# A change to a kernel

A Trainium2 kernel in Tile for eight cores. Each change is traced through the code before it is run; then its result is given, and at the end why.

## The inputs

From the reference program:

~~~python
kernel_name = 'mk_decoder_postln_d1_seqx_r8_24f122'
~~~

The reference program's inputs, by name, type and shape, before any split over the cores:

~~~text
x: bfloat16 [16, 128, 256]
ctx_512: bfloat16 [16, 128, 64]
L0_attn_Wqkv_w: bfloat16 [288, 256]
L0_attn_Wqkv_b: bfloat16 [288]
L0_attn_out_w: bfloat16 [256, 256]
L0_attn_out_b: bfloat16 [256]
L0_ffn_gate_w: bfloat16 [256, 8]
L0_ffn_base_gate_up: bfloat16 [256, 1024]
L0_ffn_base_down: bfloat16 [512, 256]
L0_ffn_expert_gate_up: bfloat16 [8, 256, 1024]
L0_ffn_expert_down: bfloat16 [8, 512, 256]
~~~

## The kernel

This version passes the check below.

~~~python
import concourse.bass as bass
import concourse.tile as tile
from concourse import mybir
from concourse.masks import make_identity
from concourse.kernels.custom_comms.mesh import tile_mesh_allgather_device
F32 = mybir.dt.float32
I32 = mybir.dt.int32
BF = mybir.dt.bfloat16
ALU = mybir.AluOpType
ACTF = mybir.ActivationFunctionType
AX = mybir.AxisListType
LIM = 1.0e25
def input_shard_spec():
    sh = ("core_a", "core_b", "hbm")
    return {"x": (sh, None, None), "ctx_512": (sh, None, None)}
def kernel(tc, ins, outs):
    nc = tc.nc
    x, ctx = ins["x"], ins["ctx_512"]
    Wqkv, bqkv = ins["L0_attn_Wqkv_w"], ins["L0_attn_Wqkv_b"]
    Wo, bo = ins["L0_attn_out_w"], ins["L0_attn_out_b"]
    gw = ins["L0_ffn_gate_w"]
    bgu, bdn = ins["L0_ffn_base_gate_up"], ins["L0_ffn_base_down"]
    egu, edn = ins["L0_ffn_expert_gate_up"], ins["L0_ffn_expert_down"]
    out = outs[0]
    NB = 2
    with (
        tc.sbuf_pool(name="const", bufs=1) as cp,
        tc.sbuf_pool(name="wt", bufs=1) as wp,
        tc.sbuf_pool(name="work", bufs=2) as sp,
        tc.sbuf_pool(name="pp", bufs=8) as ppool,
        tc.sbuf_pool(name="hp", bufs=3) as hp,
        tc.sbuf_pool(name="sgp", bufs=5) as sgp,
        tc.psum_pool(name="psm", bufs=2) as psm,
        tc.psum_pool(name="psya", bufs=1) as psya,
        tc.psum_pool(name="psyb", bufs=1) as psyb,
        tc.psum_pool(name="psx", bufs=2) as px,
    ):
        ybanks = [psya, psyb]
        wps = {}
        def bank(name):
            return px.tile([128, 4, 128], F32, name=name)
        def misc(shape, dt):
            return psm.tile(shape, dt, name="m")
        def ybank(b, shape):
            return ybanks[b].tile(shape, F32, name="y" + "ab"[b])
        wz = cp.tile([128, 224], BF, name="wz")
        nc.vector.memset(wz[:], 0.0)
        def warm(n, where="yb"):
            if where not in wps:
                wps[where] = psm.tile([128, 224], F32, name="m") if where == "m" else ybanks["ya yb".split().index(where)].tile([128, 224], F32, name=where)
            for _ in range(n):
                nc.tensor.matmul(wps[where][:], lhsT=wz[:, 0:128], rhs=wz[:], start=True, stop=True, skip_group_check=True)
            if where != "yb":
                del wps[where]
        xb = cp.tile([128, NB, 256], BF, name="xb")
        nc.scalar.dma_start(out=xb[:, 0, :], in_=x[0])
        wq_s = cp.tile([128, 2, 256], BF, name="wq_s")
        nc.sync.dma_start(out=wq_s[:], in_=Wqkv[0:256, :].rearrange("(c p) d -> p c d", p=128))
        wkv_s = cp.tile([32, 256], BF, name="wkv_s")
        nc.sync.dma_start(out=wkv_s[:], in_=Wqkv[256:288, :])
        nc.sync.dma_start(out=xb[:, 1, :], in_=x[1])
        ident = cp.tile([128, 128], BF, name="ident")
        make_identity(nc, ident[:])
        brow = cp.tile([128, 288], BF, name="brow")
        borow = cp.tile([128, 256], BF, name="borow")
        nc.vector.memset(brow[:], 0.0)
        nc.vector.memset(borow[:], 0.0)
        nc.scalar.dma_start(out=brow[0:1, :], in_=bqkv.rearrange("(o e) -> o e", o=1))
        cb_s = cp.tile([128, NB, 64], BF, name="cb_s")
        nc.sync.dma_start(out=cb_s[:], in_=ctx.rearrange("b p d -> p b d"))
        wo_s = cp.tile([128, 2, 256], BF, name="wo_s")
        nc.sync.dma_start(out=wo_s[:], in_=Wo.rearrange("(c p) d -> p c d", p=128))
        gw_s = cp.tile([128, 2, 8], BF, name="gw_s")
        nc.sync.dma_start(out=gw_s[:], in_=gw.rearrange("(c p) e -> p c e", p=128))
        nc.sync.dma_start(out=borow[0:1, :], in_=bo.rearrange("(o e) -> o e", o=1))
        gus, dns = [], []
        for e in range(9):
            g = wp.tile([128, 2, 1024], BF, name=f"gu{e}")
            d = wp.tile([128, 4, 256], BF, name=f"dn{e}")
            gs = bgu if e == 0 else egu[e - 1]
            ds = bdn if e == 0 else edn[e - 1]
            nc.sync.dma_start(out=g[:], in_=gs.rearrange("(c p) n -> p c n", p=128))
            nc.sync.dma_start(out=d[:], in_=ds.rearrange("(c p) n -> p c n", p=128))
            gus.append(g)
            dns.append(d)
        WkP = cp.tile([128, 2, 2, 128], BF, name="WkP")
        nc.vector.memset(WkP[:], 0.0)
        bkP = cp.tile([128, 2, 128], BF, name="bkP")
        nc.vector.memset(bkP[:], 0.0)
        onesr = cp.tile([128, 128], BF, name="onesr")
        nc.vector.memset(onesr[:], 0.0)
        nc.vector.memset(onesr[0:1, :], 1.0)
        cpads = []
        for b in range(NB):
            cpad = cp.tile([128, 2, 4, 128], BF, name=f"cpad{b}")
            nc.vector.memset(cpad[:], 0.0)
            cpads.append(cpad)
        vA = cp.tile([128, NB, 17], BF, name="vA")
        nc.vector.memset(vA[:], 1.0)
        vX = []
        for b in range(NB):
            v_ = cp.tile([128, 8, 9], BF, name=f"vX{b}")
            nc.vector.memset(v_[:], 1.0)
            vX.append(v_)
        mhalf = cp.tile([128, 1], F32, name="mhalf")
        nc.gpsimd.memset(mhalf[:], -0.5)
        epsc = cp.tile([128, 1], F32, name="epsc")
        nc.gpsimd.memset(epsc[:], 1e-5)
        NEG = -1.0e30
        mk = cp.tile([128, 2, 128], BF, name="mk")
        nc.gpsimd.memset(mk[:, 1, :], 0.0)
        nc.gpsimd.affine_select(out=mk[:, 1, :], in_=mk[:, 1, :], pattern=[[1, 128]],
                                compare_op=ALU.is_ge, fill=NEG, base=0, channel_multiplier=-1)
        mk01 = cp.tile([128, 128], BF, name="mk01")
        nc.gpsimd.memset(mk01[:], 1.0)
        nc.gpsimd.affine_select(out=mk01[:], in_=mk01[:], pattern=[[1, 128]],
                                compare_op=ALU.is_ge, fill=0.0, base=0, channel_multiplier=-1)
        for gi in range(2):
            nc.gpsimd.tensor_copy(
                out=bkP[:, gi, :].rearrange("p (j r) -> p j r", j=4)[:, :, gi * 16:gi * 16 + 16],
                in_=brow[:, 256:272].unsqueeze(1).to_broadcast([128, 4, 16]))
        for b in range(NB):
            for gi in range(4):
                nc.gpsimd.tensor_copy(
                    out=cpads[b][:, :, gi, :].rearrange("p c (j r) -> p c j r", j=4)[:, :, :, gi * 8:gi * 8 + 8],
                    in_=cb_s[:, b, :].rearrange("p (c j d) -> p c j d", c=2, j=4))
        for b in range(NB):
            nc.gpsimd.tensor_copy(out=vX[b][:, :, 0:8], in_=cb_s[:, b, :].rearrange("p (g d) -> p g d", g=8))
        pre = cp.tile([128, 1], F32, name="pre")
        onesf = cp.tile([128, 1], F32, name="onesf")
        nc.gpsimd.memset(onesf[:], 1.0)
        xT = cp.tile([128, 2, 256], BF, name="xT")
        WT = cp.tile([128, 2, 288], BF, name="WT")
        bT = cp.tile([128, 4], F32, name="bT")
        def prep_x(b):
            ps = misc([128, 2, 128], BF)
            for dc in range(2):
                nc.tensor.transpose(ps[:, dc, :], xb[:, b, dc * 128:(dc + 1) * 128], ident[:])
            nc.vector.tensor_copy(out=xT[:, :, b * 128:(b + 1) * 128], in_=ps[:])
        def prep_w():
            pw = []
            for dc in range(2):
                ps = px.tile([128, 288], BF, name="xf"[dc])
                for c in range(2):
                    nc.tensor.transpose(ps[:, c * 128:(c + 1) * 128], wq_s[:, c, dc * 128:(dc + 1) * 128], ident[:])
                pw.append(ps)
            yield
            for dc in range(2):
                ps = pw[dc]
                nc.tensor.transpose(ps[:, 256:288], wkv_s[:, dc * 128:(dc + 1) * 128], ident[0:32, 0:32])
                if dc == 0:
                    nc.scalar.copy(out=WT[:, 0, :], in_=ps[:])
                else:
                    nc.vector.tensor_copy(out=WT[:, 1, :], in_=ps[:])
            yield
            for gi in range(2):
                nc.vector.tensor_copy(
                    out=WkP[:, :, gi, :].rearrange("p c (j r) -> p c j r", j=4)[:, :, :, gi * 16:gi * 16 + 16],
                    in_=WT[:, :, 256:272].unsqueeze(2).to_broadcast([128, 2, 4, 16]))
        def prep_bias():
            ps = misc([128, 4], F32)
            for c in range(2):
                nc.tensor.matmul(ps[:, c:c + 1], lhsT=brow[:, c * 128:(c + 1) * 128], rhs=onesr[:, 0:1], start=True, stop=True)
            for gi in range(2):
                nc.tensor.matmul(ps[:, 2 + gi:3 + gi], lhsT=bkP[:, gi, :], rhs=onesr[:, 0:1], start=True, stop=True)
            nc.vector.tensor_copy(out=bT[:], in_=ps[:])
        qTs, kPs = [None] * NB, [None] * NB
        def project_q(b):
            tb = slice(b * 128, (b + 1) * 128)
            qT = qTs[b] = cp.tile([128, 2, 128], BF, name=f"qT{b}")
            ps = misc([128, 2, 128], F32)
            for c in range(2):
                for dc in range(2):
                    nc.tensor.matmul(ps[:, c, :], lhsT=WT[:, dc, c * 128:(c + 1) * 128], rhs=xT[:, dc, tb], start=(dc == 0), stop=(dc == 1))
            yield
            nc.vector.tensor_tensor(out=qT[:], in0=ps[:], in1=bT[:, 0:2].unsqueeze(2).to_broadcast([128, 2, 128]), op=ALU.add)
        def project_k(b):
            tb = slice(b * 128, (b + 1) * 128)
            kP = kPs[b] = cp.tile([128, 2, 128], BF, name=f"kP{b}")
            if b == 0:
                ps = [px.tile([128, 128], F32, name=n)[:] for n in "xf"]
            else:
                both = misc([128, 2, 128], F32)
                ps = [both[:, gi, :] for gi in range(2)]
            for gi in range(2):
                for dc in range(2):
                    nc.tensor.matmul(ps[gi], lhsT=WkP[:, dc, gi, :], rhs=xT[:, dc, tb], start=(dc == 0), stop=(dc == 1))
            yield
            nc.scalar.activation(out=kP[:, 0, :], in_=ps[0], func=ACTF.Identity, bias=bT[:, 2:3])
            if b == 0:
                nc.vector.tensor_scalar(out=kP[:, 1, :], in0=ps[1], scalar1=bT[:, 3:4], scalar2=None, op0=ALU.add)
            else:
                nc.scalar.activation(out=kP[:, 1, :], in_=ps[1], func=ACTF.Identity, bias=bT[:, 3:4])
        def values():
            ps = misc([128, NB, 16], F32)
            for b in range(NB):
                for dc in range(2):
                    nc.tensor.matmul(ps[:, b, :], lhsT=xT[:, dc, b * 128:(b + 1) * 128], rhs=WT[:, dc, 272:288], start=(dc == 0), stop=False)
                nc.tensor.matmul(ps[:, b, :], lhsT=onesr[:], rhs=brow[:, 272:288], start=False, stop=True)
            nc.vector.tensor_copy(out=vA[:, :, 0:16], in_=ps[:])
        mpads = [cp.tile([128, 128], BF, name=f"mpad{i}") for i in range(4)]
        sel1 = cp.tile([128, 4], F32, name="sel1")
        sel = cp.tile([128, 4, 128], BF, name="sel")
        def prep_max():
            nc.gpsimd.memset(mk[:, 0, :], 0.0)
            nc.gpsimd.affine_select(out=mk[:, 0, :], in_=mk[:, 0, :], pattern=[[-1, 128]],
                                    compare_op=ALU.is_ge, fill=NEG, base=0, channel_multiplier=1)
            for mp_ in mpads:
                nc.vector.memset(mp_[:], 0.0)
            nc.vector.tensor_reduce(out=sel1[:], in_=ident[:].rearrange("p (j r) -> p r j", j=4)[:, 0:4, :],
                                    axis=AX.X, op=ALU.add)
            nc.gpsimd.tensor_copy(out=sel[:], in_=sel1[:].unsqueeze(2).to_broadcast([128, 4, 128]))
        nblk = [0]
        def attn_block_max(qf, kf, scale, masked):
            mpad = mpads[nblk[0] % 4]
            nblk[0] += 1
            Ss = []
            for hf in range(2):
                tl = [bank("xf"[hf])[:] for _ in range(2)]
                if masked:
                    for jj in range(2):
                        nc.tensor.matmul(tl[jj], lhsT=ident[:],
                                         rhs=mk[:, 0, :].unsqueeze(1).to_broadcast([128, 4, 128]),
                                         start=True, stop=False, skip_group_check=True)
                for u in range(4):
                    for jj in range(2):
                        j = hf * 2 + jj
                        nc.tensor.matmul(tl[jj][:, u, :], lhsT=qf(j, u), rhs=kf(j, u), start=not masked, stop=True,
                                         skip_group_check=True)
                for jj in range(2):
                    j = hf * 2 + jj
                    nc.vector.tensor_reduce(out=mpad[:, 32 * j:32 * j + 4], in_=tl[jj], axis=AX.X, op=ALU.max, negate=True)
            P = []
            for hf in range(2):
                mps = misc([128, 128], BF)
                hs = slice(64 * hf, 64 * hf + 64)
                nc.tensor.transpose(mps[hs, :], mpad[:, hs], ident[:])
                mT = sp.tile([128, 128], BF, name=f"mT{hf}")
                nc.vector.tensor_copy(out=mT[hs, :], in_=mps[hs, :])
                tl = [bank("xf"[hf])[:] for _ in range(2)]
                if masked:
                    for jj in range(2):
                        nc.tensor.matmul(tl[jj], lhsT=ident[:],
                                         rhs=mk[:, 1, :].unsqueeze(1).to_broadcast([128, 4, 128]),
                                         start=True, stop=False, skip_group_check=True)
                for u in range(4):
                    for jj in range(2):
                        j = hf * 2 + jj
                        nc.tensor.matmul(tl[jj][:, u, :], lhsT=kf(j, u), rhs=qf(j, u), start=(not masked and u == 0), stop=False,
                                         skip_group_check=True)
                for u in range(4):
                    for jj in range(2):
                        j = hf * 2 + jj
                        nc.tensor.matmul(tl[jj][:, u, :], lhsT=sel[32 * j:32 * j + 32, u, :],
                                         rhs=mT[32 * j:32 * j + 32, :], start=False, stop=True,
                                         skip_group_check=True)
                for jj in range(2):
                    pt = ppool.tile([128, 4, 128], BF, name="P")
                    nc.scalar.activation(out=pt[:], in_=tl[jj], func=ACTF.Exp, scale=scale)
                    P.append(pt)
            return P
        def scores_half(hf, items, scale, mask=None):
            tl = [bank("xf"[hf])[:] for _ in range(2)]
            if mask == "pe":
                for jj in range(2):
                    nc.tensor.matmul(tl[jj], lhsT=ident[:], rhs=mk[:, 1, :].unsqueeze(1).to_broadcast([128, 4, 128]),
                                     start=True, stop=False, skip_group_check=True)
            for its in zip(items(2 * hf), items(2 * hf + 1)):
                for jj in range(2):
                    l, r, u0, n = its[jj]
                    nc.tensor.matmul(tl[jj][:, u0:u0 + n, :], lhsT=l, rhs=r, start=(mask != "pe"), stop=True, skip_group_check=True)
            P = []
            for jj in range(2):
                pt = ppool.tile([128, 4, 128], BF, name="P")
                nc.scalar.activation(out=pt[:], in_=tl[jj], func=ACTF.Exp, scale=scale)
                P.append(pt)
            return P
        def ln_agg(st, pool=True, center=None):
            mv = sp.tile([128, 2], F32, name="mv")
            nc.vector.bn_aggr(out=mv[:], in_=st)
            yield "ag"
            rs = sp.tile([128, 1], F32, name="rs")
            if pool:
                ve = sp.tile([128, 1], F32, name="ve")
                nc.vector.tensor_scalar_add(out=ve[:], in0=mv[:, 1:2], scalar1=1e-5)
                nc.gpsimd.tensor_tensor(out=rs[:], in0=ve[:], in1=mhalf[:], op=ALU.pow)
                yield "ve"
                if center is not None:
                    nc.vector.tensor_scalar(out=center[0], in0=center[1], scalar1=mv[:, 0:1], scalar2=None, op0=ALU.subtract)
            else:
                sd = sp.tile([128, 1], F32, name="sd")
                nc.scalar.activation(out=sd[:], in_=mv[:, 1:2], func=ACTF.Sqrt, bias=epsc[:])
                nc.vector.tensor_scalar(out=center[0], in0=center[1], scalar1=mv[:, 0:1], scalar2=None, op0=ALU.subtract)
                nc.vector.reciprocal(out=rs[:], in_=sd[:])
            return mv, rs
        def ln_stats(xp, pool=True, center=None):
            st = sp.tile([128, 6], F32, name="st")
            nc.vector.bn_stats(out=st[:], in_=xp)
            yield "bn"
            return (yield from ln_agg(st[:], pool, center))
        def result(g):
            while True:
                try:
                    next(g)
                except StopIteration as e:
                    return e.value
        RC = cp.tile([128, NB, 48], F32, name="RC")
        def check_all():
            hi = sp.tile([128, 96], F32, name="hi")
            ok = sp.tile([128, 96], F32, name="ok")
            okc = sp.tile([128, 1], F32, name="okc")
            rc = RC[:].rearrange("p b h -> p (b h)")
            nc.vector.tensor_scalar(out=hi[:], in0=rc, scalar1=LIM, scalar2=None, op0=ALU.is_le)
            nc.vector.scalar_tensor_tensor(out=ok[:], in0=rc, scalar=1.0 / LIM, in1=hi[:], op0=ALU.is_ge, op1=ALU.mult, accum_out=okc[:])
            ps = misc([1, 1], F32)
            nc.tensor.matmul(ps[:], lhsT=onesf[:, 0:1], rhs=okc[:], start=True, stop=True)
            cnt = cp.tile([1, 1], I32, name="cnt")
            nc.vector.tensor_copy(out=cnt[:], in_=ps[:])
            return cnt
        WoT = cp.tile([128, 2, 256], BF, name="WoT")
        x2Ts = [cp.tile([128, 2, 128], BF, name=f"x2T{b}") for b in range(NB)]
        xss = [cp.tile([128, 8, 2, 128], BF, name=f"xs{b}") for b in range(NB)]
        x2h = [cp.tile([128, 256], BF, name=f"x2h{b}") for b in range(NB)]
        x2l = [cp.tile([128, 256], BF, name=f"x2l{b}") for b in range(NB)]
        kX = [cp.tile([128, 2, 4, 128], BF, name=f"kX{b}") for b in range(NB)]
        def self_attn(b, safe):
            qT, kP = qTs[b], kPs[b]
            P = []
            if safe:
                def scores(hf, mask=None):
                    return scores_half(hf, lambda j: [
                        (kP[32 * j:32 * j + 32, gi, :], qT[32 * j:32 * j + 32, :, :], 2 * gi, 2) for gi in range(2)], 0.25, mask)
                def cut_off(pt):
                    nc.vector.tensor_tensor(out=pt[:], in0=pt[:], in1=mk01[:].unsqueeze(1).to_broadcast([128, 4, 128]), op=ALU.mult)
                P += scores(0, "pe" if b == 1 else None)
                yield "s1"
                P += scores(1)
                yield "s2"
                for j in range(2 * b, 4):
                    cut_off(P[j])
                    yield f"m{j}"
            else:
                P = attn_block_max(
                    lambda j, u: qT[32 * j:32 * j + 32, u % 2, :],
                    lambda j, u: kP[32 * j:32 * j + 32, u // 2, :], 0.25, True)
            pv = ybank(b, [128, 16, 17])
            for j in range(4):
                for u in range(4):
                    h = 8 * (u % 2) + 2 * j + u // 2
                    nc.tensor.matmul(pv[:, h, :], lhsT=P[j][:, u, :], rhs=vA[:, b, :], start=True, stop=True)
            yield "pv"
            rec = RC[:, b, 0:16]
            nc.vector.reciprocal(out=rec, in_=pv[:, :, 16])
            cx = sp.tile([128, 16, 16], BF, name="cx")
            nc.vector.tensor_tensor(out=cx[:], in0=pv[:, :, 0:16], in1=rec.unsqueeze(2).to_broadcast([128, 16, 16]), op=ALU.mult)
            yield "cx"
            ps = misc([128, 2, 128], BF)
            cxf = cx[:].rearrange("p h d -> p (h d)")
            for dc in range(2):
                nc.tensor.transpose(ps[:, dc, :], cxf[:, dc * 128:(dc + 1) * 128], ident[:])
            yield "t"
            cT = sp.tile([128, 2, 128], BF, name="cT")
            nc.vector.tensor_copy(out=cT[:], in_=ps[:])
            yield "ct"
            ao = ybank(b, [128, 256])
            nc.tensor.matmul(ao[:], lhsT=onesr[:], rhs=borow[:], start=True, stop=False)
            nc.tensor.matmul(ao[:], lhsT=ident[:], rhs=xb[:, b, :], start=False, stop=False)
            yield "rb"
            for dc in range(2):
                nc.tensor.matmul(ao[:], lhsT=cT[:, dc, :], rhs=WoT[:, dc, :], start=False, stop=(dc == 1))
            yield "ao"
            xm = sp.tile([128, 256], F32, name="xm")
            mv, rs = yield from ln_stats(ao[:], center=(xm[:], ao[:]))
            yield "st"
            x1b = sp.tile([128, 256], BF, name="x1b")
            nc.vector.tensor_scalar(out=x1b[:], in0=xm[:], scalar1=rs[:], scalar2=None, op0=ALU.mult)
            x1 = sp.tile([128, 256], F32, name="x1")
            nc.gpsimd.tensor_scalar(out=x1[:], in0=xm[:], scalar1=rs[:], scalar2=None, op0=ALU.mult)
            yield "x1"
            ps = misc([128, 2, 128], BF)
            for dc in range(2):
                nc.tensor.transpose(ps[:, dc, :], x1b[:, dc * 128:(dc + 1) * 128], ident[:])
            yield "xt"
            x1T = sp.tile([128, 2, 128], BF, name="x1T")
            nc.vector.tensor_copy(out=x1T[:], in_=ps[:])
            x1s[b] = (x1T, x1)
            yield "xc"
        def cross_attn(b, safe):
            x1T, x1 = x1s[b]
            pv = ybank(b, [128, 32, 9])
            xo = sp.tile([128, 256], F32, name="xo")
            xp = sp.tile([128, 256], F32, name="xp")
            st = sp.tile([128, 2, 6], F32, name="st2")
            def apply_v(c, P, js):
                for j in js:
                    for u in range(4):
                        g = 4 * c + j
                        nc.tensor.matmul(pv[:, 4 * g + u, :], lhsT=P[j][:, u, :], rhs=vX[b][:, g, :], start=True, stop=True)
            def finish(c):
                hs, cs = slice(16 * c, 16 * c + 16), slice(128 * c, 128 * c + 128)
                rec = RC[:, b, 16 + 16 * c:32 + 16 * c]
                nc.vector.reciprocal(out=rec, in_=pv[:, hs, 8])
                yield f"r{c}"
                nc.vector.tensor_tensor(out=xo[:, cs].rearrange("p (h d) -> p h d", h=16), in0=pv[:, hs, 0:8],
                                        in1=rec.unsqueeze(2).to_broadcast([128, 16, 8]), op=ALU.mult)
                yield f"o{c}"
                nc.vector.tensor_tensor(out=xp[:, cs], in0=xo[:, cs], in1=x1[:, cs], op=ALU.add)
                nc.vector.bn_stats(out=st[:, c, :], in_=xp[:, cs])
                yield f"f{c}"
            if safe:
                def scores(c, hf):
                    return scores_half(hf, lambda j: [
                        (kX[b][32 * j:32 * j + 32, c, u, :], x1T[32 * j:32 * j + 32, c, :], u, 1) for u in range(4)], 8.0 ** -0.5)
                P0 = scores(0, 0)
                yield "p1"
                P0 += scores(0, 1)
                yield "p2"
                apply_v(0, P0, (0, 1))
                yield "v1"
                P1 = scores(1, 0)
                yield "p3"
                P1 += scores(1, 1)
                yield "p4"
                apply_v(0, P0, (2, 3))
                yield "v2"
                if b == 0:
                    yield from finish(0)
                apply_v(1, P1, (0, 1))
                yield "v3"
                apply_v(1, P1, (2, 3))
                yield "v4"
                if b == 1:
                    yield from finish(0)
                yield from finish(1)
            else:
                for c in range(2):
                    P = attn_block_max(
                        lambda j, u: x1T[32 * j:32 * j + 32, c, :],
                        lambda j, u: kX[b][32 * j:32 * j + 32, c, u, :], 8.0 ** -0.5, False)
                    apply_v(c, P, range(4))
                    yield from finish(c)
            xm = sp.tile([128, 256], F32, name="xm2")
            mv, rs = yield from ln_agg(st[:], center=(xm[:], xp[:]))
            yield "ln"
            nc.vector.tensor_scalar(out=x2h[b][:], in0=xm[:], scalar1=rs[:], scalar2=None, op0=ALU.mult)
            yield "xh"
            ps = misc([128, 2, 128], BF)
            for dc in range(2):
                nc.tensor.transpose(ps[:, dc, :], x2h[b][:, dc * 128:(dc + 1) * 128], ident[:])
            nc.vector.scalar_tensor_tensor(out=x2l[b][:], in0=xm[:], scalar=rs[:], in1=x2h[b][:], op0=ALU.mult, op1=ALU.subtract)
            nc.vector.tensor_copy(out=x2Ts[b][:], in_=ps[:])
            if b == 0:
                nc.gpsimd.tensor_tensor(out=x2s[:], in0=x2h[b][:], in1=x2l[b][:], op=ALU.add)
            yield "x2T"
            ps = misc([128, 2, 128], BF)
            for dc in range(2):
                nc.tensor.transpose(ps[:, dc, :], x2l[b][:, dc * 128:(dc + 1) * 128], ident[:])
            yield "lt"
            x2lT = sp.tile([128, 2, 128], BF, name="x2lT")
            nc.vector.tensor_copy(out=x2lT[:], in_=ps[:])
            yield "x2lT"
            lg = misc([128, 8], F32)
            for dc in range(2):
                nc.tensor.matmul(lg[:], lhsT=x2Ts[b][:, dc, :], rhs=gw_s[:, dc, :], start=(dc == 0), stop=False)
            for dc in range(2):
                nc.tensor.matmul(lg[:], lhsT=x2lT[:, dc, :], rhs=gw_s[:, dc, :], start=False, stop=(dc == 1))
            yield "lg"
            m8 = sp.tile([128, 8], F32, name="m8")
            nc.vector.max(out=m8[:], in_=lg[:])
            mid = sp.tile([128, 1], F32, name="mid")
            nc.vector.tensor_scalar(out=mid[:], in0=m8[:, 0:1], scalar1=m8[:, 1:2], scalar2=-0.5, op0=ALU.add, op1=ALU.mult)
            top = sp.tile([128, 8], F32, name="top")
            nc.vector.tensor_scalar(out=top[:], in0=lg[:], scalar1=m8[:, 1:2], scalar2=0.5, op0=ALU.is_ge, op1=ALU.mult)
            yield "mid"
            wt = sp.tile([128, 8], F32, name="wt")
            nc.scalar.activation(out=wt[:], in_=lg[:], func=ACTF.Tanh, bias=mid[:])
            cmb = sp.tile([128, 8], BF, name="cmb")
            nc.vector.scalar_tensor_tensor(out=cmb[:], in0=wt[:], scalar=1.0, in1=top[:], op0=ALU.add, op1=ALU.mult)
            yield "cm"
            for hf in range(2):
                ps = misc([128, 4, 128], F32)
                for e in range(4):
                    ee = hf * 4 + e
                    nc.tensor.matmul(ps[:, e, :], lhsT=cmb[:, ee:ee + 1].to_broadcast([128, 128]), rhs=ident[:], start=True, stop=True)
                yield f"cb{hf}"
                cbT = sp.tile([128, 4, 128], BF, name="cbT")
                nc.scalar.copy(out=cbT[:], in_=ps[:])
                for e in range(4):
                    ee = hf * 4 + e
                    eng = nc.vector if ee < 3 else nc.gpsimd
                    eng.tensor_tensor(out=xss[b][:, ee, :, :], in0=x2Ts[b][:],
                                      in1=cbT[:, e, :].unsqueeze(1).to_broadcast([128, 2, 128]), op=ALU.mult)
                yield f"xs{hf}"
        x2s = cp.tile([128, 256], F32, name="x2s")
        x1s = {}
        def prep_wo():
            ps = misc([128, 2, 256], BF)
            for dc in range(2):
                for c in range(2):
                    nc.tensor.transpose(ps[:, dc, c * 128:(c + 1) * 128], wo_s[:, c, dc * 128:(dc + 1) * 128], ident[:])
            yield
            nc.vector.tensor_copy(out=WoT[:], in_=ps[:])
        def prep_ctx(b, c):
            ps = misc([128, 4, 128], BF)
            for i in range(4):
                nc.tensor.transpose(ps[:, i, :], cpads[b][:, c, i, :], ident[:])
            yield
            if b == 0:
                nc.scalar.copy(out=kX[b][:, c, :, :], in_=ps[:])
            else:
                nc.vector.tensor_copy(out=kX[b][:, c, :, :], in_=ps[:])
        mines = [cp.tile([128, 256], BF, name=f"mine{b}") for b in range(NB)]
        everys = [cp.tile([128, 8, 256], BF, name=f"every{b}") for b in range(NB)]
        def ffn(b):
            gs, us, ss, hs, y = {}, {}, {}, {}, []
            def tile(e, name):
                if b == 1 and e % 3 == 2:
                    return misc([128, 4, 128], F32)
                if b == 0 and e < 2:
                    return bank("xf"[e])
                return bank(name)
            def G(e):
                gs[e] = tile(e, "x")
                for ch in range(4):
                    for dc in range(2):
                        nc.tensor.matmul(gs[e][:, ch, :], lhsT=gus[e][:, dc, ch * 128:ch * 128 + 128], rhs=x2Ts[b][:, dc, :], start=(dc == 0), stop=(dc == 1))
            def U(e):
                us[e] = tile(e, "f")
                for ch in range(4):
                    co = 512 + ch * 128
                    for dc in range(2):
                        r = x2Ts[b][:, dc, :] if e == 0 else xss[b][:, e - 1, dc, :]
                        nc.tensor.matmul(us[e][:, ch, :], lhsT=gus[e][:, dc, co:co + 128], rhs=r, start=(dc == 0), stop=(dc == 1))
            def S(e):
                g = gs[e]
                sg = ss[e] = sgp.tile([128, 4, 128], F32, name="sg")
                nc.scalar.activation(out=sg[:], in_=g[:], func=ACTF.Silu)
            def H(e):
                h = hs[e] = hp.tile([128, 4, 128], BF, name="h")
                nc.vector.tensor_tensor(out=h[:], in0=us[e][:], in1=ss[e][:], op=ALU.mult)
            def D(e):
                if not y:
                    y.append(ybank(b, [128, 256]))
                for ch in range(4):
                    nc.tensor.matmul(y[0][:], lhsT=hs[e][:, ch, :], rhs=dns[e][:, ch, :], start=(e == 0 and ch == 0), stop=(e == 8 and ch == 3))
                if e == 7 and b == 1:
                    nc.tensor.matmul(y[0][:], lhsT=ident[:], rhs=x2h[b][:], start=False, stop=False)
                    nc.tensor.matmul(y[0][:], lhsT=ident[:], rhs=x2l[b][:], start=False, stop=False)
            def end():
                xm = sp.tile([128, 256], F32, name="xm3")
                z = y[0]
                if b == 0:
                    z = sp.tile([128, 256], F32, name="z")
                    nc.vector.tensor_tensor(out=z[:], in0=y[0][:], in1=x2s[:], op=ALU.add)
                mv, rs = result(ln_stats(z[:], pool=(b == 0), center=(xm[:], z[:])))
                (nc.gpsimd if b == 0 else nc.vector).tensor_scalar(out=mines[b][:], in0=xm[:], scalar1=rs[:], scalar2=None, op0=ALU.mult)
            return dict(G=G, U=U, S=S, H=H, D=D, end=end)
        def ffn_rest(f, done, ahead):
            def do(name, e):
                if 0 <= e < 9 and name + str(e) not in done:
                    f[name](e)
            for e in range(ahead):
                do("G", e)
                do("S", e)
            for e in range(9):
                do("G", e + ahead)
                do("S", e + ahead)
                do("U", e)
                do("H", e)
                if e < 7:
                    do("D", e - 1)
            for e in range(6, 9):
                do("D", e)
            f["end"]()
        def send(b):
            tile_mesh_allgather_device(tc, everys[b][:], mines[b][:], "R p f -> S p R f", replica_groups=[list(range(8))])
            nc.sync.dma_start(out=out.rearrange("(r b) p d -> b p r d", b=NB)[b], in_=everys[b][:])
        def send_parts(b):
            ev, mi = everys[b], mines[b]
            hs = [slice(0, 32), slice(32, 64), slice(64, 96), slice(96, 112), slice(112, 128)]
            with tc.collective(replica_groups=[list(range(8))], shared_outs=[ev[h, :, :] for h in hs], sems=5) as cc:
                inc = [cc.remote_dma_broadcast_einops(ev[h, :, :], mi[h, :], remote_sem=cc.sems[i], repeat="R p f -> S p R f")
                       for i, h in enumerate(hs)]
                for i, h in enumerate(hs):
                    cc.wait_inc(cc.sems[i], inc[i], acquire=[ev[h, :, :]])
            for i, h in enumerate(hs):
                (nc.sync, nc.scalar)[i % 2].dma_start(out=out.rearrange("(r b) p d -> b p r d", b=NB)[b, h], in_=ev[h, :, :])
        def chain(b, safe):
            yield from self_attn(b, safe)
            yield from cross_attn(b, safe)
        def run(g):
            for _ in g:
                pass
        def to(g, name=None):
            for at in g:
                if name is not None and at == name:
                    return
            assert name is None, name
        c0, c1, f0 = chain(0, True), chain(1, True), ffn(0)
        ET = mybir.EngineType
        with tc.manual_schedule(engines={ET.PE, ET.DVE, ET.Activation}):
            warm(11)
            pw = prep_w()
            next(pw)
            prep_x(0)
            next(pw)
            warm(3)
            to(pw)
            prep_bias()
            q0, k0, q1, k1 = project_q(0), project_k(0), project_q(1), project_k(1)
            to(q0)
            next(k0)
            to(k0)
            prep_x(1)
            warm(2)
            to(c0, "s1")
            values()
            to(c0, "s2")
            next(q1)
            warm(2)
            to(c0, "m0")
            to(q1)
            next(k1)
            to(c0, "m1")
            to(k1)
            wo = prep_wo()
            next(wo)
            warm(6)
            to(c0, "m3")
            to(wo)
            to(c0, "pv")
            to(c1, "s1")
            to(c1, "s2")
            to(c0, "cx")
            to(c0, "t")
            cx00 = prep_ctx(0, 0)
            next(cx00)
            to(c0, "ct")
            to(cx00)
            to(c0, "rb")
            to(c0, "ao")
            cx01 = prep_ctx(0, 1)
            to(cx01)
            warm(15)
            to(c0, "st")
            to(c1, "m2")
            to(c0, "x1")
            to(c1, "m3")
            to(c0, "xt")
            to(c1, "pv")
            warm(2, "ya")
            to(c0, "xc")
            to(c0, "p1")
            to(c0, "p2")
            to(c1, "cx")
            warm(3, "ya")
            to(c1, "t")
            to(c1, "ct")
            to(prep_ctx(1, 0))
            to(c1, "rb")
            to(c1, "ao")
            to(c0, "v1")
            to(c0, "p3")
            to(c1, "st")
            to(prep_ctx(1, 1))
            to(c0, "p4")
            to(c1, "x1")
            to(c0, "v2")
            warm(2, "m")
            to(c1, "xt")
            warm(4, "m")
            to(c0, "o0")
            to(c1, "xc")
            to(c0, "v3")
            to(c1, "p1")
            to(c0, "v4")
            to(c1, "p2")
            warm(4, "m")
            to(c0, "f1")
            to(c1, "v1")
            to(c1, "p3")
            warm(4, "m")
            to(c0, "ln")
            to(c1, "p4")
            to(c1, "v2")
            warm(2, "m")
            to(c0, "xh")
            nc.scalar.activation(out=pre[:], in_=mhalf[:], func=ACTF.Silu)
            to(c0, "x2T")
            to(c0, "lt")
            to(c0, "x2lT")
            f0["G"](0)
            to(c0, "lg")
            to(c0, "mid")
            to(c0, "cm")
            f0["U"](0)
            f0["G"](1)
            f0["S"](0)
            to(c1, "v3")
            to(c0, "cb0")
            f0["H"](0)
            to(c0, "xs0")
            f0["S"](1)
            to(c0, "cb1")
            to(c1, "v4")
            f0["G"](2)
            to(c1, "f0")
            to(c0, "xs1")
            f0["U"](1)
            f0["D"](0)
            f0["S"](2)
            f0["H"](1)
            to(c1, "f1")
        run(c1)
        cnt = check_all()
        nsafe = nc.values_load(cnt[0:1, 0:1], min_val=0, max_val=128 * 96)
        ffn_rest(f0, ("G0", "U0", "S0", "H0", "D0", "G1", "S1", "U1", "H1", "G2", "S2"), 2)
        with tc.If(nsafe < 128 * 96, preferred_fallthrough_block=False) as cmp:
            prep_max()
            for b in range(NB):
                run(chain(b, False))
            for b in range(NB):
                ffn_rest(ffn(b), (), 1)
        with cmp.Else():
            ffn_rest(ffn(1), (), 2)
        send(0)
        send_parts(1)
~~~

## The check

Each version is built for the chip and then run in the instruction-level simulator with its race detector on. The run must end, and the outputs must be finite and agree with the reference within bounds. A version can fail by a data race, a semaphore race, a deadlock, NaN or inf, wrong values, a read of memory that it has not written, or a refusal by the build. The simulator fills memory that was never written with NaN and refuses most reads of bytes that still belong to an earlier tile. Tile gives a tile its slot at its first write; tiles of one tag take their slots in the order in which the code first writes them, while other ready work may be reordered; a deadlock over slots is found when the kernel is built.

## Change 1, to the kernel above

~~~diff
--- before.py
+++ after.py
@@ -546,31 +546,33 @@
                 if e == 7 and b == 1:
                     nc.tensor.matmul(y[0][:], lhsT=ident[:], rhs=x2h[b][:], start=False, stop=False)
                     nc.tensor.matmul(y[0][:], lhsT=ident[:], rhs=x2l[b][:], start=False, stop=False)
+            def add():
+                if b == 0:
+                    z = sp.tile([128, 256], F32, name="z")
+                    nc.vector.tensor_tensor(out=z[:], in0=y[0][:], in1=x2s[:], op=ALU.add)
+                    y[0] = z
             def end():
                 xm = sp.tile([128, 256], F32, name="xm3")
                 z = y[0]
-                if b == 0:
-                    z = sp.tile([128, 256], F32, name="z")
-                    nc.vector.tensor_tensor(out=z[:], in0=y[0][:], in1=x2s[:], op=ALU.add)
                 mv, rs = result(ln_stats(z[:], pool=(b == 0), center=(xm[:], z[:])))
                 (nc.gpsimd if b == 0 else nc.vector).tensor_scalar(out=mines[b][:], in0=xm[:], scalar1=rs[:], scalar2=None, op0=ALU.mult)
-            return dict(G=G, U=U, S=S, H=H, D=D, end=end)
-        def ffn_rest(f, done, ahead):
-            def do(name, e):
-                if 0 <= e < 9 and name + str(e) not in done:
-                    f[name](e)
+            return dict(G=G, U=U, S=S, H=H, D=D, add=add, end=end)
+        def do(f, steps):
+            for s in steps.split():
+                f[s[0]](int(s[1:]))
+        def ffn_rest(f, ahead, other=None):
             for e in range(ahead):
-                do("G", e)
-                do("S", e)
+                do(f, f"G{e} S{e}")
             for e in range(9):
-                do("G", e + ahead)
-                do("S", e + ahead)
-                do("U", e)
-                do("H", e)
-                if e < 7:
-                    do("D", e - 1)
-            for e in range(6, 9):
-                do("D", e)
+                if e + ahead < 9:
+                    do(f, f"G{e + ahead} S{e + ahead}")
+                do(f, f"U{e} H{e}")
+                if 1 <= e < 7:
+                    do(f, f"D{e - 1}")
+                if e == 1 and other is not None:
+                    other()
+            do(f, "D6 D7 D8")
+            f["add"]()
             f["end"]()
         def send(b):
             tile_mesh_allgather_device(tc, everys[b][:], mines[b][:], "R p f -> S p R f", replica_groups=[list(range(8))])
@@ -711,17 +713,41 @@
             f0["S"](2)
             f0["H"](1)
             to(c1, "f1")
-        run(c1)
-        cnt = check_all()
+            do(f0, "G3 S3 U2")
+            to(c1, "ln")
+            do(f0, "H2 D1 G4 S4 U3")
+            to(c1, "xh")
+            do(f0, "H3 D2 G5 S5")
+            to(c1, "x2T")
+            do(f0, "U4")
+            to(c1, "lt")
+            do(f0, "H4 D3")
+            to(c1, "x2lT")
+            do(f0, "G6")
+            to(c1, "lg")
+            do(f0, "S6 U5")
+            to(c1, "mid")
+            do(f0, "H5 D4 G7")
+            to(c1, "cm")
+            do(f0, "S7 U6")
+            to(c1, "cb0")
+            cnt = check_all()
+            do(f0, "H6")
+            to(c1, "xs0")
+            do(f0, "D5 G8 S8")
+            to(c1, "cb1")
+            do(f0, "U7")
+            to(c1)
+            do(f0, "H7 D6 U8 H8 D7 D8")
+            f0["add"]()
         nsafe = nc.values_load(cnt[0:1, 0:1], min_val=0, max_val=128 * 96)
-        ffn_rest(f0, ("G0", "U0", "S0", "H0", "D0", "G1", "S1", "U1", "H1", "G2", "S2"), 2)
         with tc.If(nsafe < 128 * 96, preferred_fallthrough_block=False) as cmp:
             prep_max()
             for b in range(NB):
                 run(chain(b, False))
             for b in range(NB):
-                ffn_rest(ffn(b), (), 1)
+                ffn_rest(ffn(b), 1)
         with cmp.Else():
-            ffn_rest(ffn(1), (), 2)
+            ffn_rest(ffn(1), 2, f0["end"])
         send(0)
         send_parts(1)
~~~

### Trace

1. Hunk by hunk.
- Hunk 1a moves the residual add of `ffn(0)` into `add()`. It writes `z` (pool `sp`, tag "z", two slots) and sets `y[0] = z`.
- Hunk 1b replaces the inner `do` with a string-driven `do(f, steps)`. `ffn_rest` loses `done` and gains `other`, called at e == 1.
- Hunk 2a replaces `run(c1)` and the scheduled-elsewhere `ffn_rest(f0, ...)` by a hand interleaving inside `tc.manual_schedule`. It touches tags "x" and "f" (two banks each), "m" (two banks), "ya", "sg" (five slots) and "h" (three slots).
- Hunk 2b moves `check_all()` between c1's "cb0" and "xs0".
- Hunk 2c runs `f0["end"]` only in the Else block. The If block calls `ffn_rest(ffn(b), 1)`.

2. Is each step of `f0` run exactly once, counting those already there (G0, U0, G1, S0, H0, S1, G2, U1, D0, S2, H1)? The new strings give G3 to G8, S3 to S8, U2 to U8, H2 to H8 and D1 to D8. Each index from 0 to 8 appears once per letter. D0 carries `start=(e == 0 and ch == 0)` and D8 carries the stop; D1 to D8 stand in ascending order. The sum is complete.

3. Does the parser mishandle a step? `f[s[0]](int(s[1:]))` on "G3" calls `f["G"](3)`. "add" and "end" are called by key, not through `do`. The guard `if e + ahead < 9` replaces the old range test, and `1 <= e < 7` gives D0 to D5, followed by "D6 D7 D8". This is the old order.

4. Can the fixed order on PE, DVE and Activation deadlock over tag "x"? Its writes in order are G0, U0, G2, G3, and so on to G8, because `b == 0 and e < 2` puts G0 and U0 on "x".
- G2 needs G0 freed by S0, which is earlier. G3 needs U0 freed by H0, earlier.
- G4 needs S2 and G5 needs S3; both are earlier.
- G6 follows "H4 D3" and needs S4 from "H2 D1 G4 S4 U3".
- G7 needs S5. G8 needs S6, which ran in "S6 U5".
Every release lies earlier in the order.

5. The same for tag "f": G1, U1, U2, up to U8. U2 needs S1. U3 needs H1. U4 needs H2, from the second string. U5 needs H3, U6 needs H4, U7 needs H5. U8, in "H7 D6 U8 H8", needs H6, issued just after `check_all`. The first two "f" tiles also need c1's p4 Exps, which precede. No cycle is found.

6. Are "sg" and "h" deep enough? S5 needs H0, S6 H1, S7 H2 and S8 H3; all are earlier, H3 by a wide margin. For "h", H3 needs D0, H4 needs D1, H5 D2, H6 D3, H7 D4 and H8 D5. D5 stands in "D5 G8 S8", before "H7 D6 U8 H8". H3, after "D1", still has D0 behind it.

7. Tag "m", now with `check_all` in the middle. In order: A is c1's x2T transpose, B is "lt", C is `lg`, D is the cb0 tile, E is the [1, 1] count, F is the cb1 tile.
- C needs A's copy to `x2Ts`, issued at "x2T". D needs B's copy, issued at "x2lT".
- E is written while D is still unread, so it needs C. C's readers are `max`, the `top` op and the Tanh; the Tanh is issued in "cm", before `check_all`.
- F needs E or D. E's copy into `cnt` is on DVE in `check_all`; D's `scalar.copy` is in "xs0". Both precede "cb1".
`ffn(0)` takes no "m" tile, since that needs `b == 1`. This closes.

8. Does `check_all` read `RC` too soon? It reads all 96 columns. c0 writes its 48 by "f1". c1 writes columns 0 to 15 at "cx", 16 to 31 in `finish(0)` and 32 to 47 in `finish(1)`; `to(c1, "f1")` precedes the new strings. All columns are written, and nothing of c1 after "f1" writes `RC`.

9. Do the `to` names exist in that order? After "f1" c1 yields "ag", "ve", "ln", "xh", "x2T", "lt", "x2lT", "lg", "mid", "cm", "cb0", "xs0", "cb1", "xs1". `to(c1)` without a name exhausts it, so xs1's products for `xss[1]` 4 to 7 are written. c0 stopped at "xs1", its last yield, with nothing left undone.

10. Bank "ya": `y[0]` for `ffn(0)` is opened at D0 and read by `add()` on DVE after D8. The interleaved c1 work writes only "m" banks, so no other `first_mm` reaches this group's bank; the Trainium skill's PSUM page makes a shared bank × quadrant the hazard. `add()` has one PSUM input and one SBUF input, which VectorE allows. `x2s` was written by gpsimd at c0's "x2T".

11. Is `z` still valid when `f0["end"]` reads it in Else? Tag "z" has two slots. Tile 1 is written before the branch. The If block makes one more, from `ffn(0)`; `ffn(1)` makes none. The second slot serves it and tile 1 is not overwritten. How the builder records a release inside one branch is not printed; no later tile needs that slot.

12. Is `mines[0]` written on both paths before `send(0)`? Else: `other()` at e == 1 calls `end`, which writes `mines[0]` on gpsimd. If: `ffn(0)` with b = 0 runs `add` and `end`. `mines[1]` is likewise written only in the branches before `send_parts(1)`. Both paths define it.

13. In Else, does `end` collide with ffn(1)'s own `end`? "xm3" gets two tiles for two slots. "st", "mv" and "rs" rotate with readers that follow directly in the code. `end` for b = 0 uses no PSUM and no Sqrt, as `pool=(b == 0)`. For b = 1 `add()` does nothing and `z` is the PSUM bank, as before.

14. In the If block, chain(0) rewrites `x2s` and takes "ya" again. `add()` has already read both in the code before the branch, so these are tracked write-after-read dependencies. `mk[:, 0, :]` and `sel` still come from `prep_max()` there.

15. Are values altered? Gating, sums and normalisation keep their operands and dtypes; only the order differs. Tanh between Silu calls gives no wrong function, since the compiler places a load before each activation that needs one.

16. Weighing: no slot cycle, missing write or altered number is found. The riskiest new access is the read of `z` across the branch, closed by the two slots of tag "z" and the `add()` before `values_load`. The forecast is a pass, with small doubt about release bookkeeping in a branch.

Verdict before the run: it passes the check (chance of passing: 87 in 100).

### Result

The version passed the check.

## Why change 1 passed

A near version deadlocked:

~~~text
concourse.bass_interp.DeadlockException: Deadlock detected!
Tile ya_1235 (needed by I-1236, InstMatmult from kernel.py::350) is waiting for a slot of tag 'ya' (without tag= or offset=, a tile's tag is its name) of pool 'psya' (bufs=1); all of that tag's slots are held by ya_872.
If the tiles on a line above must be live at the same time, raise bufs= for their tag or give some of them another tag.
Core 0, ins I-1237, InstMatmult from kernel.py::350 deadlocked waiting for instruction I-1236, InstMatmult from kernel.py::350 to start in instruction I-1237
[cut]
~~~

From that version to this one:

~~~diff
--- before.py
+++ after.py
@@ -547,13 +547,15 @@
                     nc.tensor.matmul(y[0][:], lhsT=ident[:], rhs=x2h[b][:], start=False, stop=False)
                     nc.tensor.matmul(y[0][:], lhsT=ident[:], rhs=x2l[b][:], start=False, stop=False)
+            def add():
+                if b == 0:
+                    z = sp.tile([128, 256], F32, name="z")
+                    nc.vector.tensor_tensor(out=z[:], in0=y[0][:], in1=x2s[:], op=ALU.add)
+                    y[0] = z
             def end():
                 xm = sp.tile([128, 256], F32, name="xm3")
                 z = y[0]
-                if b == 0:
-                    z = sp.tile([128, 256], F32, name="z")
-                    nc.vector.tensor_tensor(out=z[:], in0=y[0][:], in1=x2s[:], op=ALU.add)
                 mv, rs = result(ln_stats(z[:], pool=(b == 0), center=(xm[:], z[:])))
                 (nc.gpsimd if b == 0 else nc.vector).tensor_scalar(out=mines[b][:], in0=xm[:], scalar1=rs[:], scalar2=None, op0=ALU.mult)
-            return dict(G=G, U=U, S=S, H=H, D=D, end=end)
+            return dict(G=G, U=U, S=S, H=H, D=D, add=add, end=end)
         def do(f, steps):
             for s in steps.split():
@@ -571,4 +573,5 @@
                     other()
             do(f, "D6 D7 D8")
+            f["add"]()
             f["end"]()
         def send(b):
@@ -737,4 +740,5 @@
             to(c1)
             do(f0, "H7 D6 U8 H8 D7 D8")
+            f0["add"]()
         nsafe = nc.values_load(cnt[0:1, 0:1], min_val=0, max_val=128 * 96)
         with tc.If(nsafe < 128 * 96, preferred_fallthrough_block=False) as cmp:
~~~

The place most likely to break is bank "ya", a single-slot tag (`tc.psum_pool(name="psya", bufs=1)`). `ffn(0)` opens its accumulator there at D0, before the branch. In the If arm, `chain(0, False)` needs the same slot for `pv = ybank(b, [128, 16, 17])`, a tile of tag "ya". The slot comes free only after the accumulator's last reader.

In the passing version that reader is `nc.vector.tensor_tensor(out=z[:], in0=y[0][:], in1=x2s[:], op=ALU.add)`, run by `f0["add"]()` before `values_load`. After it `y[0] = z`, so `f0["end"]`, handed to the Else arm as `other`, touches only SBUF.

In the near version the add sat inside `end()`, so the old accumulator was still read in the Else arm. Written before the If and read inside it, the accumulator kept its slot until the If ended, so the release lay behind code that had to take the slot first. The message says it: a tile of tag 'ya' needed by an InstMatmult waits while "all of that tag's slots are held by ya_872". The waiter's line, kernel.py::350, counts to the `pv` matmul in `self_attn`. The only "ya" tile written there before the branch is the first of its tag, so the waiter is the If arm's `pv`. The last "ya" tile before it is `ffn(0)`'s accumulator, which is therefore ya_872.

The deciding rule comes from the message and the code: one slot, bufs=1, must be released before its next tile's first write.

On a chip. No chip run of this version is shown, and a pass in the simulator leaves that open.

The trace in hindsight. The forecast was right. Step 14 decided it: "`add()` has already read both in the code before the branch" is the very fact that frees "ya", though it was treated as a write-after-read matter and not as a slot release. Step 16 named "the read of `z` across the branch" as the riskiest access; the near run shows that the "ya" slot was the riskier place.

Step 7 holds: with two "m" slots and D still unread, E needs C's slot, and F needs the slot of E or D, whose last readers are both issued before "cb1". 

The pass does not settle step 11's doubt about releases in a branch, since no later tile needs that slot.

To carry over. When the last read of a tile is moved into one arm of an If, check whether either arm takes a slot of that tile's tag; if one does, then with bufs=1, as here, the tile must have its last reader before the branch.
